# A change to a kernel

A Trainium2 kernel in raw Bass. Each change is traced through the code before it is run; then its result is given, and at the end why.

## The inputs

From the reference program:

~~~python
kernel_name = 'mk_xattn_ffn_d1_seqx_r4_10a197'
~~~

The reference program's inputs, by name, type and shape:

~~~text
x: float32 [16, 112, 256]
ctx_1024: float32 [16, 375, 256]
L0_xattn_w_sim: float32 [768]
L0_xattn_b_sim: float32 [1]
L0_xattn_W_qv: float32 [1024, 256]
L0_xattn_b_qv: float32 [256]
L0_ffn_ln1_w: float32 [4, 256]
L0_ffn_ln2_w: float32 [4, 256]
L0_ffn_wq: float32 [4, 256, 1024]
L0_ffn_wk: float32 [4, 256, 256]
L0_ffn_wv: float32 [4, 256, 256]
L0_ffn_wo: float32 [4, 1024, 256]
L0_ffn_wr: float32 [4, 256, 8]
L0_ffn_wg: float32 [4, 8, 256, 512]
L0_ffn_wu: float32 [4, 8, 256, 512]
L0_ffn_wd: float32 [4, 8, 512, 256]
~~~

## The kernel

This version passes the check below. Parts that the changes do not touch are left out, as marked.

~~~python
from contextlib import ExitStack
import concourse.bass as bass
from concourse import mybir
ALU = mybir.AluOpType
ACT = mybir.ActivationFunctionType
AX_X = mybir.AxisListType.X
F32 = mybir.dt.float32
BF16 = mybir.dt.bfloat16
U32 = mybir.dt.uint32
I32 = mybir.dt.int32
B, S, D = 16, 112, 256
CTX = 375
CR = 125
CB = CTX // CR
L, NH, NKV, HD = 4, 16, 4, 64
FF, E, TOPK = 512, 8, 2
KD = D // 128
GB = 4
GN = GB * S
# ... lines 20 to 24 left out
SLOT = 128
DECS = 5
PARTS = ((0, 9), (9, 16))
PN = max(z - a for a, z in PARTS)
WHOLE = -(-(PARTS[0][1] * S * TOPK - E * (SLOT - 1)) // SLOT)
NT = B * S * TOPK // SLOT + E - 1
# ... lines 31 to 36 left out
assert NT % 2 == 1 and WHOLE % 2 == 0
# ... lines 38 to 42 left out
C_ID, C_H = 0, 128
# ... lines 44 to 59 left out
def constants():
# ... lines 61 to 76 left out
    c[:, C_G:C_G + E] = SLOT * (WHOLE + np.arange(E))
# ... lines 78 to 84 left out
    return c
class Steps:
    def __init__(self, engine, sem, base):
        self.engine, self.sem, self.base, self.n = engine, sem, base, 0
    def __call__(self, instruction):
        self.n += 1
        instruction.then_inc(self.sem, 1)
        self.engine.wait_ge(self.sem, self.base + self.n)
def xattn_ffn(nc, x, ctx_1024, w_sim, b_sim, W_qv, b_qv, ln1_w, ln2_w, wq, wk, wv, wo, wr, wg, wu, wd, const, out):
    with ExitStack() as stack:
        def sb(name, shape, dt=F32):
            return stack.enter_context(nc.sbuf_tensor(name, shape, dt))
        def sem(name):
            return stack.enter_context(nc.semaphore(name))
# ... lines 99 to 104 stand in the diff
        wd_s = arena[:, 16384:24576]
        at = [0]
        def part(width, p=128):
            at[0] += width
            assert at[0] <= 24576
            return arena[0:p, at[0] - width:at[0]]
        dec = [part(CB * D, CR).rearrange("p (c d) -> p c d", c=CB) for _ in range(DECS)]
        decT = part(KD * CTX).rearrange("p (k j) -> p k j", k=KD)
        enc = part(B * D, S).rearrange("p (b d) -> p b d", b=B)
        encT = part(8 * KD * S).rearrange("p (b k i) -> p b k i", b=8, k=KD)
        hqT = part(4 * KD * S).rearrange("p (b k i) -> p b k i", b=4, k=KD)
        ehT = part(4 * KD * S).rearrange("p (b k i) -> p b k i", b=4, k=KD)
        e3T = part(KD * S).rearrange("p (k i) -> p k i", k=KD)
        attn = [part(CTX + 1, S) for _ in range(2)]
# ... lines 119 to 137 left out
        QKW = KD * (NH + NKV) * HD
        qk = sb("qk", [128, QKW + 10 * TN])
        q_flat = [qk[:, c * QKW:c * QKW + 8 * TN] for c in range(2)]
        qT = [q.rearrange("p (n t) -> p n t", n=8) for q in q_flat]
        k_flat = [qk[:, c * QKW + 8 * TN:c * QKW + 10 * TN] for c in range(2)]
        keys = [k.rearrange("p (x t) -> p x t", x=2) for k in k_flat]
        raw = qk[:, 0:KD * (NH + NKV) * HD].rearrange("p (k n) -> p k n", k=KD)
        xe = [sb(f"xe{u}", [128, D])[:, :] for u in range(2)]
        res_l = qk[0:S, 0:B * D].rearrange("p (b d) -> p b d", b=B)
        v_s = sb("v_s", [S, GB, NKV * HD])
        parena = sb("parena", [128, NH * S])
        prob = parena[0:S, :].rearrange("q (n k) -> q n k", n=NH)
        tarena = sb("tarena", [128, NKV * GN])
        probT = tarena[0:S, :].rearrange("k (n t) -> k n t", n=NKV)
# ... lines 152 to 161 stand in the diff
        cst = sb("cst", [128, C_END])
        ident = cst[:, C_ID:C_ID + 128]
        rows_b = sb("rows_b", [128, 2, S], BF16)
        causal_b = sb("causal_b", [128, 2, S], BF16)
        low_b = sb("low_b", [S, S], BF16)
        ones_b = sb("ones_b", [S, S], BF16)
        ln1T = sb("ln1T", [128, L + 1, KD])
        ln2T = sb("ln2T", [128, L, KD])
        wr_s = sb("wr_s", [128, L, KD, E])
        wsT = sb("wsT", [128, 3, KD])
        bsim = sb("bsim", [S, 1])
        lg = sb("lg", [S, 2, E])
        top = sb("top", [S, B, 8])
        idx = sb("idx", [S, B, 8], U32)
# ... lines 176 to 193 left out
        tef = sb("tef", [1, NK - WHOLE, 2 * E])
        tes = sb("tes", [1, NK - WHOLE])
        tew = sb("tew", [1, NK - WHOLE])
# ... lines 197 to 199 left out
        rsum = sb("rsum", [S, 2, NH])
        rrec = sb("rrec", [S, NH])
        gate = sb("gate", [S, 2, PN])
        er = sb("er", [128, 2, 2])
        g_tmp = sb("g_tmp", [S, GB + PN])
        ms1, r1 = sb("ms1", [S, GB]), sb("r1", [S, GB])
        ms2, r2 = sb("ms2", [S, B]), sb("r2", [S, PN])
        xsq = sb("xsq", [S, 2, D], BF16)
        ps = stack.enter_context(nc.psum_tensor("ps", [128, 8, 512], F32))
        ld_const, ld_const2, ld_xw, ld_ln = sem("ld_const"), sem("ld_const2"), sem("ld_xw"), sem("ld_ln")
        ld_dec = [sem(f"ld_dec{i}") for i in range(DECS)]
        ld_x = [sem(f"ld_x{i}") for i in range(4)]
        ld_wq = sem("ld_wq")
        ld_wo, ld_wv, ld_mw, ld_raw, aw_ready = (sem(n) for n in ("ld_wo", "ld_wv", "ld_mw", "ld_raw", "aw_ready"))
# ... lines 214 to 219 stand in the diff
        scattered = [sem(f"scattered{i}") for i in range(2)]
        c_bf, z_ready = sem("c_bf"), sem("z_ready")
        enc_ready, xT_done, decT_ready, encT_ready, e3_ready = (sem(n) for n in ("enc_ready", "xT_done", "decT_ready", "encT_ready", "e3_ready"))
        sim_done, max_ready, exp_done, rec_ready, attn_ready, aT_done, aT_ready, hq_done, hq_ready = (sem(n) for n in (
            "sim_done", "max_ready", "exp_done", "rec_ready", "attn_ready", "aT_done", "aT_ready", "hq_done", "hq_ready"))
        bt_top, bt_exp, bt_row, bt_col, hc_ready, wm_ready = (sem(n) for n in (
            "bt_top", "bt_exp", "bt_row", "bt_col", "hc_ready", "wm_ready"))
        eh_ready, xb_ready, p_done, r_ready, x_ready = (sem(n) for n in ("eh_ready", "xb_ready", "p_done", "r_ready", "x_ready"))
        p_v, p_qk, p_sc, p_pt, p_ot, p_wo, p_t2, p_lg, p_t1, p_rt = (sem(n) for n in (
            "p_v", "p_qk", "p_sc", "p_pt", "p_ot", "p_wo", "p_t2", "p_lg", "p_t1", "p_rt"))
        a_v, a_exp, a_pt, a_ot, a_sq1, a_xn1, a_t1, a_sq2, a_t2, a_rt = (sem(n) for n in (
            "a_v", "a_exp", "a_pt", "a_ot", "a_sq1", "a_xn1", "a_t1", "a_sq2", "a_t2", "a_rt"))
        d_rope, d_max, d_norm, d_wo, d_lg, d_x, d_yr, d_oh, d_rt, d_pos, d_te, d_out, d_gate = (sem(n) for n in (
# ... lines 233 to 239 stand in the diff
        ZP = 112
        zero = tarena[0:ZP, 0:5 * DX].rearrange("p (r d) -> p r d", r=5)
        rows = ZP * 5
        ZERO_STORES = HROWS // rows
        assert HROWS % rows == 0
        block = stack.enter_context(nc.Block())
        def bc(ap, axis, shape):
            return ap.unsqueeze(axis).to_broadcast(shape)
        def alone(engine):
            engine.sem_inc(passed, 1)
        def score_bank(b, p):
            return 2 * p if b else 2 - 2 * p
        def heads(b, p):
            n = score_bank(b, p)
            return ps[0:S, n:n + 2, 0:GN].rearrange("q n (h k) -> q n h k", k=S)
        @block.sync
        def _(sp):
# ... lines 257 to 279 left out
            sp.dma_start(ln1T[:, L, :], ln1_w[0].rearrange("(p k) -> p k", k=KD)).then_inc(ld_ln, 16)
            sp.dma_start(ln2T[:, :, :], ln2_w.rearrange("l (p k) -> p l k", k=KD)).then_inc(ld_ln, 16)
            sp.dma_start(wr_s[:, :, :, :], wr.rearrange("l (p k) e -> p l k e", k=KD)).then_inc(ld_ln, 16)
            def layer_of(a, l):
                return a[l] if isinstance(l, int) else a[bass.ds(l, 1)].rearrange("a r c -> (a r) c")
            def raw_weights(l):
                for w, c0, c1 in ((wq, 0, NH * HD), (wk, NH * HD, (NH + NKV) * HD)):
                    sp.dma_start(raw[:, :, c0:c1], layer_of(w, l).rearrange("(p k) n -> p k n", k=KD)).then_inc(ld_raw, 16)
            def value_weights(l):
                sp.dma_start(wv_s[:, :, :], layer_of(wv, l).rearrange("(p k) n -> p k n", k=KD)).then_inc(ld_wv, 16)
            def out_weights(l, piece):
                j, p = piece // 2, piece % 2
                quarter = layer_of(wo, l).rearrange("(p j i d) n -> j d p i n", p=2, j=2, i=4)[j]
                sp.dma_start(wo_s[64 * j:64 * j + 64, 4 * p:4 * p + 4, :], quarter[:, p]).then_inc(ld_wo, 16)
# ... lines 294 to 304 stand in the diff
            load_dec(7)
            load_dec(8)
            value_weights(0)
            for piece in range(4):
                load_dec(9 + piece)
                out_weights(0, piece)
            for b in range(13, B):
                load_dec(b)
            sp.wait_ge(st_zero, ZERO_STORES * 16)
            for u in range(2):
                sp.dma_start(sorted_y[u:u + 1, :], zero[u:u + 1, 0, 0:D]).then_inc(st_ye[u], 16)
            sp.wait_ge(r_ready, B)
            sp.dma_start(res_d, res).then_inc(st_res, 16)
            sp.wait_ge(x_ready, B)
            def layer_io(l, last):
# ... lines 320 to 325 left out
                def load_tile(T, u, peeled=False):
                    if not peeled:
                        sp.wait_ge(m_r, l * NT + T - 1)
                        alone(sp)
                    for c in range(4):
                        src = sorted_x[bass.ds((NT - 1) * SLOT - T * SLOT, SLOT), 64 * c:64 * c + 64]
                        sp.dma_start(xe[u][32 * c:32 * c + 32, :].rearrange("j (r x) -> j r x", r=4),
                                     src.rearrange("(r j) x -> j r x", r=4)).then_inc(ld_xe[u], 16)
                def load_factors(T, u, peeled=False):
                    if not peeled:
                        sp.wait_ge(m_h, l * NT + T - 1)
                        alone(sp)
                    sp.dma_start(er[:, u, :], sorted_x[bass.ds((NT - 1) * SLOT - T * SLOT, SLOT), D + 1:D + 3]).then_inc(ld_er[u], 16)
                def store_tile(T, u):
                    sp.wait_ge(m_y, l * NT + T + 1)
                    sp.dma_start(sorted_y[bass.ds(T * SLOT, SLOT), :], ye[u]).then_inc(st_ye[u], 16)
# ... lines 342 to 372 left out
                for i in range(2, WHOLE // 2 - 1):
                    pair(i)
                sp.wait_ge(scattered[1], (l + 1) * 16 * (B - PARTS[0][1]) * TOPK)
                alone(sp)
                with sp.Fori(WHOLE // 2 - 1, NT // 2 - 1) as i:
# ... lines 378 to 392 left out
        def _(pool):
            pool.memset(tarena[:, :], 0.0).then_inc(z_ready, 1)
# ... lines 395 to 399 left out
            assert ZERO_FROM >= 0
            eps = Steps(pool, g_eps, 0)
            def norm_factors(out, var, at=0):
                width = var.shape[-1]
                alone(pool)
# ... lines 405 to 420 left out
            def arrange_weights(n):
                pool.wait_ge(ld_raw, n * 16 * 2)
                alone(pool)
                for k in range(KD):
                    for h in range(2):
                        for a in range(2):
                            for p in range(2):
                                src = raw[:, k, 0:NH * HD].rearrange("x (p j i h a d) -> x p h a i j d", p=2, j=2, i=4, h=2, a=2)[:, p, h, a]
                                dst = wqk_s[:, k, 2 + 4 * p:6 + 4 * p, :].rearrange("x i (j a h d) -> x h a i j d", j=2, a=2, h=2)[:, h, a]
                                pool.tensor_copy(dst, src)
                            src = raw[:, k, NH * HD:(NH + NKV) * HD].rearrange("x (p j h a d) -> x h a p j d", p=2, j=2, h=2, a=2)[:, h, a]
                            dst = wqk_s[:, k, 0:2, :].rearrange("x p (j a h d) -> x h a p j d", j=2, a=2, h=2)[:, h, a]
                            last = pool.tensor_copy(dst, src)
                last.then_inc(aw_ready, 1)
            def gather(l, b):
                if b >= 2:
                    pool.wait_ge(d_yr, l * B + b - 1)
                alone(pool)
                for k in range(TOPK):
                    pool.indirect_dma_start(
                        out=y_in[:, b % 2, k, :], out_offset=None,
                        in_=sorted_y[0:FIRST * SLOT, :] if b < PARTS[0][1] else sorted_y,
                        in_offset=bass.IndirectOffsetOnAxis(ap=pos[:, b, k:k + 1], axis=0)).then_inc(gathered[b % 2], 16)
# ... lines 444 to 477 left out
            def scatter(h, b):
                for k in range(TOPK):
                    pool.indirect_dma_start(
                        out=sorted_x if h == 0 else sorted_x[0:HROWS - WHOLE * SLOT, :],
                        out_offset=bass.IndirectOffsetOnAxis(ap=pos_x[:, b, k:k + 1], axis=0),
                        in_=x_sb[:, b, :], in_offset=None).then_inc(scattered[h], 16)
            def scatter_first(l, a, z):
                if a == 0:
                    pool.wait_ge(d_pos, l * 2 + 1)
                    alone(pool)
                for b in range(a, z):
                    scatter(0, b)
            def move_rows(l):
# ... lines 491 to 493 left out
                alone(pool)
# ... lines 495 to 507 left out
            for i in range(-4, B + 4):
# ... lines 509 to 524 left out
                if ZERO_FROM <= i < B:
                    n = i - ZERO_FROM
                    pool.dma_start(sorted_x[rows * n:rows * n + rows, :].rearrange("(r p) d -> p r d", p=ZP), zero).then_inc(st_zero, 16)
# ... lines 528 to 540 left out
            for b in range(PARTS[0][1], B):
                i = b - PARTS[0][1]
                for k in range(TOPK):
                    pool.indirect_dma_start(
                        out=y_late[i][:, k, :], out_offset=None, in_=sorted_y,
                        in_offset=bass.IndirectOffsetOnAxis(ap=pos[:, b, k:k + 1], axis=0)).then_inc(late[i], 16)
        @block.tensor
        def _(pe):
            pe.wait_ge(ld_const, 16)
            def turn(b):
                pe.wait_ge(ld_dec[b % DECS], (b // DECS + 1) * 16)
                for k in range(KD):
                    for c in range(CB):
                        last = pe.transpose(ps[:, k, c * CR:c * CR + CR],
                                            dec[b % DECS][:, c, :].rearrange("p (m k) -> p k m", k=KD)[:, k], ident[0:CR, 0:CR])
                    last.then_inc(xT_done, 1)
                pe.wait_ge(enc_ready, b + 1)
                for k in range(KD):
                    last = pe.transpose(ps[:, 2, k * S:k * S + S],
                                        enc[:, b, :].rearrange("p (m k) -> p k m", k=KD)[:, k], ident[0:S, 0:S])
# ... lines 561 to 569 left out
            def batt_rows(m):
                pe.wait_ge(max_ready, 4 * m + 4)
                return pe.transpose(ps[0:2, 4, BT_ROW:BT_ROW + S], simmax[:, 2 * m:2 * m + 2], ident[0:S, 0:S])
            def batt_columns(m):
# ... lines 574 to 576 left out
                return pe.transpose(ps[0:S, 4, BT_COL:BT_COL + 2], batt_row, ident[0:2, 0:2])
# ... lines 578 to 585 left out
            def turn_attn(b):
                pe.wait_ge(attn_ready, b + 1)
                for c in range(CB):
                    last = pe.transpose(ps[0:CR, 4, c * S:c * S + S], attn[b % 2][:, c * CR:c * CR + CR], ident[0:S, 0:S])
# ... lines 590 to 616 left out
            def norm_turn(l, g, k, bank, at):
                if k == 0:
                    pe.wait_ge(a_xn1, l * B + 2 * g + 2)
                for u in range(2):
                    last = pe.transpose(ps[:, bank, at + u * S:at + u * S + S],
                                        xn1[:, u, :].rearrange("p (m k) -> p k m", k=KD)[:, k], ident[0:S, 0:S])
# ... lines 623 to 654 left out
            def layer(l, last_layer):
                def turn_probs(b, unit):
# ... lines 657 to 661 left out
                    for i in range(4):
                        last = pe.transpose(ps[0:S, 4 + j, i * S:i * S + S], prob[:, p * 8 + j * 4 + i, :], ident[0:S, 0:S])
# ... lines 664 to 675 left out
                def turn_x(b):
                    pe.wait_ge(d_wo, l * B + b + 1)
                    for k in range(KD):
                        last = pe.transpose(ps[:, 7, k * S:k * S + S],
                                            x_sb[:, b, 0:D].rearrange("p (m k) -> p k m", k=KD)[:, k], ident[0:S, 0:S])
# ... lines 681 to 687 left out
                def out_project(b, p):
                    pe.wait_ge(a_ot, l * 32 + 2 * b + p + 1)
                    for i in range(4):
                        last = pe.matmul(ps[0:S, 6, 0:D], oT[:, p, i * S:i * S + S], wo_s[:, 4 * p + i, :],
                                         start=(p == 0 and i == 0), stop=(p == 1 and i == 3))
                    if p:
                        last.then_inc(p_wo, 1)
                def count_rows(h, bank):
                    pe.wait_ge(d_oh, l * 2 + h + 1)
                    N = (PARTS[h][1] - PARTS[h][0]) * TOPK
                    out_w = (N + 1) * E
                    hot = oh_b[h][:, :, :].rearrange("p a e -> p (a e)")
                    pe.matmul(ps[0:S, bank, RANKS:RANKS + out_w], ones_b[:, :], hot[:, 0:out_w], start=True, stop=False)
                    for n in range(2, N + 1):
                        pe.matmul(ps[0:S, bank, RANKS + n * E:RANKS + out_w], ones_b[:, :], hot[:, E:E + out_w - n * E],
                                  start=False, stop=False)
                    pe.matmul(ps[0:S, bank, RANKS:RANKS + out_w], low_b[:, :], hot[:, E:E + out_w], start=False, stop=True).then_inc(p_rt, 1)
                wr_l = wr_s[:, bass.ds(l, 1), :, :].rearrange("p a k e -> p (a k) e")
                def up(T, u, e, w, bank, done):
                    for k in range(KD):
# ... lines 708 to 727 stand in the diff
                    return pe.value_load(tile_e[0:1, bass.ds(T, 1)], min_val=0, max_val=E - 1)
                def early_turns(T):
                    n = l + 1
                    if T == AHEAD + 3:
                        pe.wait_ge(d_rt, l * 2 + 2)
                        for k in range(KD):
                            norm_turn(n, 0, k, 7, k * TN)
                    if T == AHEAD + 7:
                        norm_turn(n, 1, 0, 5, 256)
                    if T == AHEAD + 8:
                        pe.wait_ge(a_t1, n * B + 3)
                        norm_turn(n, 1, 1, 5, 256)
                def early_heads(T):
                    n, m = l + 1, T - AHEAD - 3
# ... lines 742 to 748 left out
                def iteration(b):
                    g, odd = b // 2, b % 2
                    more = g + 1 < NP
                    if b:
# ... lines 753 to 766 left out
                        if b == B - 1:
                            pe.wait_ge(ld_mw, (l + 1) * 16 * 3 * E)
                            pe.wait_ge(d_te, l * 2 + 1)
                            e0, e1 = expert_of(0), expert_of(1)
# ... lines 771 to 776 left out
                    else:
# ... lines 778 to 780 left out
                        elif more:
                            heads_of(l, g + 1, 2, 0)
                        else:
                            pe.wait_ge(m_xT, l * NT + 1)
                            up(0, 0, e0, wg_s, 0, m_g)
# ... lines 786 to 794 left out
                    elif odd:
                        up(0, 0, e0, wu_s, 1, m_u)
# ... lines 797 to 803 left out
                    else:
                        pe.wait_ge(a_exp, l * 32 + 2 * b + 2)
                        if odd:
                            pe.wait_ge(m_xT, l * NT + 2)
                            up(1, 1, e1, wg_s, 2, m_g)
                    if b == RANK_STEP:
                        count_rows(0, 3)
                    if b == 0:
                        pe.wait_ge(moe_done, l + 1)
                    if not odd:
                        pe.wait_ge(a_v, l * NP + g + 1)
                    if odd and g + 2 < NP:
                        pe.wait_ge(a_pt, l * 64 + b * 4 + 3)
                        for k in range(KD):
                            norm_turn(l, g + 2, k, 4, k * TN)
                    weigh(b)
                def tile(T, u, n, first=False, early=False, end=False, count=False):
                    e = expert_of(T)
                    if not first:
# ... lines 823 to 829 stand in the diff
                    if early:
                        early_turns(T)
                    up(T, u, e, wu_s, 2 * u + 1, m_u)
                    if first:
                        turn_x(B - 1)
# ... lines 835 to 842 stand in the diff
                    tile(i * 2, 0, i + 1)
# ... lines 844 to 850 stand in the diff
                tile(2, 0, 2, count=True)
                tile(3, 1, 3)
                for i in range(2, WHOLE // 2):
                    pair(i)
                pe.wait_ge(d_te, l * 2 + 2)
                alone(pe)
                with pe.Fori(WHOLE // 2, AHEAD // 2) as i:
# ... lines 858 to 867 stand in the diff
                if i >= 3:
                    project(i - 3, 0)
                if i >= 0:
                    if i % 2 == 0:
                        if i:
                            contexts(i // 2 - 1)
                        batt_rows(i // 2)
                    else:
                        batt_columns(i // 2)
                    turn_attn(i)
                if i + 2 < B:
                    turn(i + 2)
                if i >= 3:
# ... lines 881 to 911 left out
        def _(act):
# ... lines 913 to 926 left out
            def normalise(b, out):
                act.wait_ge(factors_ready[out], b + 1)
                src, dst, done = (res[:, b, :], x_sb[:, b, 0:D], x_ready) if out else (x_sb[:, b, 0:D], enc[:, b, :], enc_ready)
                act.activation(dst, src, ACT.Identity, bias=shift[out][:, b:b + 1], scale=rstd[out][:, b:b + 1]).then_inc(done, 1)
# ... lines 931 to 966 left out
            def copy_in(l, g, k, bank, at, turned=2):
                act.wait_ge(p_t1, l * B + 2 * g + turned)
                if not isinstance(l, int):
                    alone(act)
                scale = ln1T[:, l, k:k + 1] if isinstance(l, int) else ln1T[:, bass.ds(l, 1), k]
# ... lines 972 to 984 left out
            def layer(l, last_layer):
# ... lines 986 to 988 left out
                def copy_outputs(b, p):
                    act.wait_ge(p_ot, l * 32 + 2 * b + p + 1)
                    act.activation(oT[:, p, :], ps[:, 6 + p, 0:GN], ACT.Copy).then_inc(a_ot, 1)
# ... lines 992 to 997 left out
                def copy_out(b):
                    act.wait_ge(p_t2, l * B + b + 1)
                    alone(act)
                    for k in range(KD):
                        last = act.activation(x2T[:, k, :], ps[:, 7, k * S:k * S + S], ACT.Copy,
                                              scale=ln2T[:, bass.ds(l, 1), k])
                    last.then_inc(a_t2, 1)
                def gate_exponents(h):
                    act.wait_ge(d_gate, l * 2 + h + 1)
                    n = PARTS[h][1] - PARTS[h][0]
                    act.activation(gate[:, 1, 0:n], gate[:, 0, 0:n], ACT.Exp).then_inc(a_rt, 1)
                def scale_tile(T, u):
                    act.wait_ge(m_r, l * NT + T + 1)
                    alone(act)
                    for k in range(KD):
                        last = act.activation(xeT[u][:, k, :], xeT[u][:, k, :], ACT.Copy, scale=ln2T[:, bass.ds(l, 1), k])
                    last.then_inc(m_xT, 1)
                def tanh(T, u, n):
                    act.wait_ge(m_g, l * NT + T + 1)
                    act.wait_ge(ld_er[u], l * 16 * TILES[u] + n * 16)
                    if not (isinstance(T, int) and T == 0):
# ... lines 1019 to 1028 stand in the diff
                        copy_outputs(b - 1, 0)
                        copy_outputs(b - 1, 1)
                    if not odd and 0 < g < NP - 1:
                        for k in range(KD):
                            copy_in(l, g + 1, k, 4, k * TN)
                    if b + LEAD - 1 < B:
                        square_in(l, b + LEAD - 1)
                    if b:
                        exponents(l, b, 0)
                        exponents(l, b, 1)
                    else:
                        for u in range(2):
                            act.wait_ge(st_ye[u], l * 16 * TILES[u] + 16)
                    if not odd:
# ... lines 1043 to 1060 left out
                def early(T, place):
                    n, at = l + 1, T - AHEAD
# ... lines 1063 to 1071 left out
                        if at == 2:
                            norm_in(n, 0)
                        if at == 3:
                            square_in(n, 2)
                        if at == 4:
                            square_in(n, 3)
                        if at == 5:
                            norm_in(n, 1)
                        if at == 7:
                            copy_in(n, 1, 0, 5, 256, 1)
                        if at == 8:
                            copy_in(n, 1, 1, 5, 256)
                def tile(T, u, n, first=False, ahead=False, end=False):
                    tanh(T, u, n)
# ... lines 1086 to 1099 stand in the diff
                copy_outputs(B - 1, 1)
                copy_hidden(0)
                tile(1, 1, 1, first=True)
                tile(2, 0, 2)
                tile(3, 1, 2)
                gate_exponents(1)
                with act.Fori(2, AHEAD // 2) as i:
                    tile(i * 2, 0, i + 1)
                    tile(i * 2 + 1, 1, i + 1)
                for T in range(AHEAD, NT):
                    tile(T, T % 2, T // 2 + 1, ahead=not last_layer, end=(T == NT - 1))
                if not last_layer:
                    exponents(l + 1, 0, 0, 0, 2)
                copy_hidden(NT - 1)
                if not last_layer:
                    exponents(l + 1, 0, 0, 2, 8)
                    exponents(l + 1, 0, 1)
            act.dma_start(dec[0], ctx_1024[0].rearrange("(c p) d -> p c d", p=CR)).then_inc(ld_dec[0], 16)
            for i in range(-4, B):
                if i >= 1:
                    copy_hq(i - 1)
                if i >= 1 and i % 2:
                    batt_exponents(i // 2)
                if 0 <= i + 3 < B:
# ... lines 1124 to 1126 left out
                if i >= 0:
# ... lines 1128 to 1130 left out
                    elif i:
# ... lines 1132 to 1170 left out
        def _(dve):
            step = Steps(dve, dx, 0)
            def spread_of(src, b, out):
                if b:
                    dve.wait_ge(var_ready[out], b)
                alone(dve)
                step(dve.bn_stats(stats[out], src))
                alone(dve)
# ... lines 1179 to 1232 left out
            def combine(step, l, b):
                rows = [y_in[:, b % 2, k, :] for k in range(TOPK)]
                if l == L and b >= PARTS[0][1]:
                    dve.wait_ge(late[b - PARTS[0][1]], 16 * TOPK)
                    rows = [y_late[b - PARTS[0][1]][:, k, :] for k in range(TOPK)]
# ... lines 1238 to 1240 left out
                step(dve.scalar_tensor_tensor(out=row, in0=rows[0], scalar=wts[:, b, 0:1], in1=row, op0=ALU.mult, op1=ALU.add))
                dve.scalar_tensor_tensor(out=row, in0=rows[1], scalar=wts[:, b, 1:2], in1=row,
# ... lines 1243 to 1247 left out
            def rotate(step, l, g, m, bank, between=None):
# ... lines 1249 to 1252 left out
                if m == 0 and not (isinstance(l, int) and l == 0 and g == 0):
# ... lines 1254 to 1258 left out
                alone(dve)
                dve.stream_shuffle(rope[m % 2][:, :], ps[:, bank, 0:GN], [(i + 16) % 32 for i in range(32)]).then_inc(step.sem, 1)
                step.n += 1
                dve.tensor_tensor(tokens(out_c), tokens(ps[:, bank, 0:GN]), bc(cst[:, C_COS:C_COS + S], 1, [128, GB, S]), ALU.mult)
                dve.wait_ge(step.sem, step.base + step.n)
                ins = dve.tensor_tensor(tokens(rope[m % 2][:, :]), tokens(rope[m % 2][:, :]),
                                        bc(cst[:, C_SIN:C_SIN + S], 1, [128, GB, S]), ALU.mult)
                if m == 0:
                    if between and g > 1:
                        ins.then_inc(step.sem, 1)
                        step.n += 1
                        between(2 * g - 3)
                        dve.wait_ge(step.sem, step.base + step.n)
# ... lines 1272 to 1280 left out
            def layer(l, last_layer):
# ... lines 1282 to 1295 left out
                def top_two(b):
                    dve.wait_ge(d_lg, l * B + b + 1)
                    alone(dve)
                    step(dve.max(top[:, b, :], lg[:, b % 2, :]))
                    alone(dve)
# ... lines 1301 to 1335 left out
                def starts_of_first():
# ... lines 1337 to 1339 left out
                    fit = tef[:, 0:WHOLE, 0:E]
                    step(dve.tensor_tensor(fit, bc(ends[0:1, 0, :], 1, [1, WHOLE, E]),
                                           bc(cst[0:1, C_T:C_T + WHOLE], 2, [1, WHOLE, E]), ALU.is_le))
                    step(dve.tensor_reduce(tes[:, 0:WHOLE], fit, AX_X, ALU.add))
                    dve.tensor_copy(tile_e[:, 0:WHOLE], tes[:, 0:WHOLE]).then_inc(d_te, 1)
# ... lines 1345 to 1350 left out
                def place_first(part):
# ... lines 1352 to 1362 left out
                    step(dve.tensor_scalar(far, rank, float(WHOLE * SLOT), float(E * SLOT), ALU.is_ge, ALU.mult))
# ... lines 1364 to 1387 left out
                def experts_of_later():
                    T = NK - WHOLE
                    step(dve.tensor_tensor(tef[:, :, :], bc(ends[0:1, :, :].rearrange("p a e -> p (a e)"), 1, [1, T, 2 * E]),
                                           bc(cst[0:1, C_T + WHOLE:C_T + NK], 2, [1, T, 2 * E]), ALU.is_le))
# ... lines 1392 to 1394 left out
                    dve.tensor_scalar(tile_e[:, WHOLE + E:NT], tes[:, :], float(E - 1), None, ALU.min).then_inc(d_te, 1)
# ... lines 1396 to 1406 left out
                def turn_tile(T, u, n):
                    dve.wait_ge(ld_xe[u], l * 64 * TILES[u] + n * 64)
                    if not (isinstance(T, int) and T < 2):
                        dve.wait_ge(m_u, l * NT + T - 1)
                    alone(dve)
                    dve.transpose(xeT[u][:, :, :].rearrange("p k (r j) -> p k r j", r=4),
                                  xe[u].rearrange("p (r i k) -> p k r i", r=4, k=KD)).then_inc(m_r, 1)
# ... lines 1414 to 1460 left out
                        turn_tile(0, 0, 1)
                        turn_tile(1, 1, 1)
                    if l == 0 and b == 0:
                        dve.wait_ge(x_ready, B)
                        dve.sem_inc(d_x, B - LEAD)
                        dve.sem_inc(d_yr, B - LEAD)
                    if b == RANK_STEP:
                        copy_ranks(0, 3)
                        tiles_of_first()
                    if b == RANK_STEP + 1:
                        place_first(0)
                def hidden(T, u):
                    inner = Steps(dve, dm, l * NT + T)
# ... lines 1474 to 1481 stand in the diff
                    dve.tensor_copy(ye[u], ps[:, 6, u * D:u * D + D]).then_inc(m_y, 1)
                def finish(b):
                    combine(step, L, b)
                    step(dve.tensor_scalar(x_sb[:, b, 0:D], x_sb[:, b, 0:D], CLIP, -CLIP, ALU.min, ALU.max))
                    if b % GB == 0:
                        dve.wait_ge(ld_res, 16 * (b // GB + 1))
                    dve.tensor_tensor(x_sb[:, b, 0:D], x_sb[:, b, 0:D], res_l[:, b, :], ALU.add).then_inc(d_out, 1)
                def early(T):
                    n, at = l + 1, T - AHEAD
                    if 3 <= at < 3 + LOADS:
                        rotate(step, n, 0, at - 3, 7)
                    if at < LEAD:
# ... lines 1494 to 1499 stand in the diff
                        take_logits(B - 1)
                        top_two(B - 1)
                        choose(1)
# ... lines 1503 to 1509 stand in the diff
                hidden(0, 0)
                turn_tile(2, 0, 2)
                add_attention(B - 1)
                tile(1, 1, 1, first=True)
                factors(1)
                tile(2, 0, 1, count=True)
                place_second()
                tile(3, 1, 2)
                tile(4, 0, 2)
                experts_of_later()
                tile(5, 1, 3)
                gates(1)
                alone(dve)
                with dve.Fori(3, AHEAD // 2) as i:
                    pair(i)
                for T in range(AHEAD, NT - 1):
                    tile(T, T % 2, T // 2 + T % 2)
                    if last_layer and T > AHEAD:
                        finish(T - AHEAD - 1)
# ... lines 1529 to 1534 stand in the diff
                if not last_layer:
                    maxima(step, l + 1, 0, 1)
                copy_result(NT - 1, 0, NT // 2 + 1)
                if last_layer:
                    for b in range(NT - 2 - AHEAD, B):
                        finish(b)
                else:
                    dve.wait_ge(m_y, (l + 1) * NT)
                    dve.sem_inc(moe_done, 1)
                    assert step.n == (DVE_LAYER if l else DVE_FIRST), step.n
            def startup():
                dve.wait_ge(ld_const2, 16)
                dve.wait_ge(z_ready, 4)
                dve.tensor_copy(tile_e[:, WHOLE:WHOLE + E], cst[0:1, C_E:C_E + E])
# ... lines 1549 to 1583 left out
            mix_weights(B - 2)
            maxima(turns, 0, 0, 0)
            mix_weights(B - 1)
            add_rows(B - 2)
            maxima(turns, 0, 0, 1)
            add_rows(B - 1)
            dve.sem_inc(moe_done, 1)
            assert turns.n == DVE_LEAD
            for l in range(L):
                layer(l, l == L - 1)
RANKS = 256
OUT_PIECES = ((0, 4), (4, 8), (8, 12), (12, 14), (14, 15), (15, 16))
BT_ROW, BT_COL, BT_HC = 3 * S, 4 * S, 4 * S + 2
X_PIECES = ((0, 1), (1, 4), (4, 8), (8, B))
# ... lines 1598 to 1603 stand in the diff
        "L0_ffn_wd"]
def kernel(**inputs):
    import numpy as _np
    import concourse.bacc as _bacc
    from concourse import mybir as _mybir
    from concourse.bass_utils import run_bass_kernel_spmd as _run
    nc = _bacc.Bacc("TRN2", target_bir_lowering=False, num_devices=1)
    arrays, args = {}, []
    given = {name: _np.ascontiguousarray(inputs[name]) for name in _INS}
    given["constants"] = constants()
    for name, a in given.items():
        arrays[f"in_{name}_dram"] = a
        args.append(nc.dram_tensor(f"in_{name}_dram", a.shape, _mybir.dt.from_np(a.dtype), kind="ExternalInput").ap())
    args.append(nc.dram_tensor("out_0_dram", (B, S, D), _mybir.dt.float32, kind="ExternalOutput").ap())
# ... lines 1618 to 1620 left out
~~~

## The check

Each version is built for the chip and then run in the instruction-level simulator with its race detector on. The run must end, and the outputs must be finite and agree with the reference within bounds. A version can fail by a data race, a semaphore race, a deadlock, NaN or inf, wrong values, a read of memory that it has not written, or a refusal by the build. The simulator fills memory that was never written with NaN and refuses most reads of bytes that still belong to an earlier tile. The race detector takes semaphore waits and drains, with what follows from them, as order. Queue order serves between TensorE's matmuls and transposes, except in the row-tile case below; on another engine it does not order a compute instruction's write after an earlier compute instruction's read, whatever the distance. It also counts as data races, when nothing orders them, two engines on one PSUM bank and 32-partition quadrant, reads included; two matmuls from different row tiles of one tiling mode into one bank and quadrant; and two Pool instructions in which different Q7 cores both read or both write the same 16 partitions, the cores being counted from each operand's start partition. A wait on an engine's compute instruction covers its earlier compute instructions. Most reads of SBUF or PSUM bytes last written under another tensor's name are refused, padding included.

## Change 1, to the kernel above

~~~diff
--- before.py
+++ after.py
@@ -99,6 +99,7 @@
         sorted_x = nc.dram_tensor("sorted_x", [HROWS, DX], F32, kind="Internal").ap()
         sorted_y = nc.dram_tensor("sorted_y", [HROWS, D], F32, kind="Internal").ap()
         res_d = nc.dram_tensor("res_d", [S, B, D], F32, kind="Internal").ap()
+        hid_d = [nc.dram_tensor(f"hid_d{u}", [2, 128, 4, 64], F32, kind="Internal").ap() for u in range(2)]
         arena = sb("arena", [128, 3 * E * KD * FF])
         wg_s = arena[:, 0:8192]
         wu_s = arena[:, 8192:16384]
@@ -152,10 +153,12 @@
         y_late = [arena[0:S, i * TOPK * D:(i + 1) * TOPK * D].rearrange("p (k d) -> p k d", k=TOPK) for i in range(B - PARTS[0][1])]
         xeT = [sb(f"xeT{u}", [128, KD, SLOT]) for u in range(2)]
         th = parena[:, 1024:1536]
-        hid = [parena[:, 512:1024], tarena[:, 0:512]]
-        hidT = tarena[:, 512:1024].rearrange("p (c t) -> p c t", c=4)
+        hid = parena[:, 512:1024]
+        hidB = [tarena[:, 0:512], parena[:, 0:512]]
         ye = [tarena[:, 1024 + 256 * u:1280 + 256 * u] for u in range(2)]
         oT = sb("oT", [128, 2, GN])
+        hidG = [tarena[:, 512:1024], oT[:, :, :].rearrange("p a n -> p (a n)")[:, 0:512]]
+        hidT = hidG[0].rearrange("p (c t) -> p c t", c=4)
         rope = [sb(f"rope{i}", [128, GN]) for i in range(2)]
         xn1 = sb("xn1", [S, 2, D])
         x2T = sb("x2T", [128, KD, S])
@@ -214,6 +217,8 @@
         ld_xe = [sem(f"ld_xe{i}") for i in range(2)]
         ld_er = [sem(f"ld_er{i}") for i in range(2)]
         st_ye = [sem(f"st_ye{i}") for i in range(2)]
+        st_hid = [sem(f"st_hid{i}") for i in range(2)]
+        ld_hid = [sem(f"ld_hid{i}") for i in range(2)]
         st_res, st_zero, st_out, ld_res = sem("st_res"), sem("st_zero"), sem("st_out"), sem("ld_res")
         gathered = [sem(f"gathered{i}") for i in range(2)]
         late = [sem(f"late{b}") for b in range(PARTS[0][1], B)]
@@ -233,7 +238,7 @@
             "d_rope", "d_max", "d_norm", "d_wo", "d_lg", "d_x", "d_yr", "d_oh", "d_rt", "d_pos", "d_te", "d_out", "d_gate"))
         m_g, m_u, m_th, m_dn, moe_done = (sem(n) for n in ("m_g", "m_u", "m_th", "m_dn", "moe_done"))
         m_xT, m_tanh, m_hT = (sem(n) for n in ("m_xT", "m_tanh", "m_hT"))
-        m_r, m_h, m_y = (sem(n) for n in ("m_r", "m_h", "m_y"))
+        m_r, m_h, m_y, m_z = (sem(n) for n in ("m_r", "m_h", "m_y", "m_z"))
         dv, dm, dx, passed = sem("dv"), sem("dm"), sem("dx"), sem("passed")
         g_eps, g_r1, g_r2, g_rope = (sem(n) for n in ("g_eps", "g_r1", "g_r2", "g_rope"))
         var_ready, factors_ready = ([sem(f"{n}{i}") for i in ("e", "o")] for n in ("var", "factors"))
@@ -294,11 +299,11 @@
             def expert_weights(l):
                 for e in range(E):
                     sp.wait_ge(p_wo, l * B + e + 1)
-                    for w, s, k in ((wg, wg_s, KD), (wu, wu_s, KD), (wd, wd_s, 4)):
-                        src = w[l] if isinstance(l, int) else w[bass.ds(l, 1)].rearrange("a e r c -> (a e) r c")
-                        src = src.rearrange("e (p k) n -> p e k n", k=k)
-                        sp.dma_start(s[:, 1024 * e:1024 * e + 1024].rearrange("p (k n) -> p k n", k=k),
-                                     src[:, e]).then_inc(ld_mw, 16)
+                    for w, s in ((wg, wg_s), (wu, wu_s)):
+                        sp.dma_start(s[:, 1024 * e:1024 * e + 1024].rearrange("p (k n) -> p k n", k=KD),
+                                     w[l].rearrange("e (p k) n -> p e k n", k=KD)[:, e]).then_inc(ld_mw, 16)
+                    sp.dma_start(wd_s[:, 1024 * e:1024 * e + 1024].rearrange("p (h x) -> p h x", h=2),
+                                 wd[l].rearrange("e (h p w) n -> p e h (w n)", h=2, w=2)[:, e]).then_inc(ld_mw, 16)
             load_dec(5)
             load_dec(6)
             raw_weights(0)
@@ -708,20 +713,27 @@
                         last = pe.matmul(ps[:, bank, :], xeT[u][:, k, :], w[:, bass.ds(e * 1024 + k * 512, 512)],
                                          start=(k == 0), stop=(k == KD - 1))
                     last.then_inc(done, 1)
-                def turn_hidden(T, u):
+                def turn_hidden(T):
+                    n = l * (EARLY + 1) + min(T, EARLY)
                     pe.wait_ge(m_h, l * NT + T + 1)
-                    if not (isinstance(T, int) and T == 0):
-                        pe.wait_ge(m_hT, l * NT + T)
+                    if T:
+                        pe.wait_ge(m_hT, n)
                     for c in range(4):
                         last = pe.transpose(ps[:, 4, c * SLOT:c * SLOT + SLOT],
-                                            hid[u].rearrange("p (m c) -> p c m", c=4)[:, c], ident)
+                                            hid.rearrange("p (h m w) -> p h w m", h=2, w=2)[:, c // 2, c % 2], ident)
                     last.then_inc(m_th, 1)
-                def down(T, u, e):
-                    pe.wait_ge(m_hT, l * NT + T + 1)
+                def down(T, u, n, e):
+                    if n is None:
+                        pe.wait_ge(m_hT, l * (EARLY + 1) + min(T, EARLY) + 1)
+                        rows = hidT
+                    else:
+                        pe.wait_ge(ld_hid[u], l * HID * 16 + n * 16)
+                        rows = hidG[u].rearrange("p (h t w) -> p h w t", h=2, w=2)
                     if not (isinstance(T, int) and T == 0):
                         pe.wait_ge(m_y, l * NT + T)
                     for c in range(4):
-                        last = pe.matmul(ps[:, 6, u * D:u * D + D], hidT[:, c, :], wd_s[:, bass.ds(e * 1024 + c * D, D)],
+                        chunk = rows[:, c, :] if n is None else rows[:, c // 2, c % 2, :]
+                        last = pe.matmul(ps[:, 6, u * D:u * D + D], chunk, wd_s[:, bass.ds(e * 1024 + c * D, D)],
                                          start=(c == 0), stop=(c == 3))
                     last.then_inc(m_dn, 1)
                 def expert_of(T):
@@ -823,7 +835,8 @@
                         pe.wait_ge(m_xT, l * NT + T + 1)
                         pe.wait_ge(m_h, l * NT + T - 1)
                         up(T, u, e, wg_s, 2 * u, m_g)
-                        turn_hidden(T - 1, 1 - u)
+                        if isinstance(T, int) and T <= EARLY:
+                            turn_hidden(T - 1)
                     if count:
                         pe.wait_ge(d_lg, (l + 1) * B)
                         count_rows(1, 7)
@@ -835,8 +848,12 @@
                     if early:
                         early_heads(T)
                     if early and end:
+                        pe.wait_ge(m_h, l * NT + NT - 1)
                         scores(l + 1, 0, 0)
-                    down(T - 1, 1 - u, expert_of(T - 1))
+                    if isinstance(T, int) and T <= EARLY:
+                        down(T - 1, 1 - u, None, expert_of(T - 1))
+                    elif not (isinstance(T, int) and T == EARLY + 1):
+                        down(T - 2, u, n - 1 - u - EARLY // 2, expert_of(T - 2))
                     if first:
                         route_logits(B - 1)
                 def pair(i):
@@ -844,7 +861,7 @@
                     tile(i * 2 + 1, 1, i + 2)
                 for b in range(B):
                     iteration(b)
-                turn_hidden(0, 0)
+                turn_hidden(0)
                 for p in range(2):
                     out_project(B - 1, p)
                 tile(1, 1, 2, first=True)
@@ -858,10 +875,11 @@
                     pair(i)
                 for T in range(AHEAD, NT):
                     tile(T, T % 2, (T + 1) // 2 + 1, early=not last_layer, end=(T == NT - 1))
-                turn_hidden(NT - 1, 0)
+                down(NT - 2, 1, HID, expert_of(NT - 2))
+                turn_hidden(NT - 1)
                 if not last_layer:
                     scores(l + 1, 0, 1)
-                down(NT - 1, 0, expert_of(NT - 1))
+                down(NT - 1, 0, None, expert_of(NT - 1))
             for i in range(-2, B):
                 if i + 1 >= 0 and i + 1 < B:
                     similar(i + 1)
@@ -1019,10 +1037,29 @@
                         act.wait_ge(m_h, l * NT + T)
                     act.activation(th, ps[:, 2 * u, :], ACT.Tanh, scale=er[:, u, 0:1]).then_inc(m_tanh, 1)
                 def copy_hidden(T):
-                    act.wait_ge(m_th, l * NT + T + 1)
-                    if not (isinstance(T, int) and T == 0):
-                        act.wait_ge(m_dn, l * NT + T)
+                    act.wait_ge(m_th, l * (EARLY + 1) + min(T, EARLY) + 1)
+                    if T:
+                        act.wait_ge(m_dn, l * NT + (T if T < EARLY else T - 1))
                     act.activation(hidT, ps[:, 4, :].rearrange("p (c t) -> p c t", c=4), ACT.Copy).then_inc(m_hT, 1)
+                def store_hidden(T, u, n):
+                    act.wait_ge(m_z, l * 2 * HID + T - EARLY + 1)
+                    alone(act)
+                    if not (isinstance(T, int) and T < EARLY + 2):
+                        act.wait_ge(ld_hid[u], l * HID * 16 + n * 16)
+                        alone(act)
+                    for r in range(4):
+                        act.dma_start(hid_d[u][:, :, r, :].rearrange("h (c i) x -> i (h c) x", c=4),
+                                      hidB[u][32 * r:32 * r + 32, :].rearrange("i (g x) -> i g x", g=8)).then_inc(st_hid[u], 16)
+                def load_hidden(T, u, n):
+                    act.wait_ge(st_hid[u], l * HID * 64 + n * 64 + 64)
+                    alone(act)
+                    if isinstance(T, int) and T < EARLY + 2:
+                        act.wait_ge(m_dn, l * NT + EARLY)
+                    else:
+                        act.wait_ge(m_dn, l * NT + T - 1)
+                    alone(act)
+                    act.dma_start(hidG[u].rearrange("p (h x) -> p h x", h=2),
+                                  hid_d[u].rearrange("h p r x -> p h (r x)")).then_inc(ld_hid[u], 16)
                 def iteration(b):
                     g, odd = b // 2, b % 2
                     if b:
@@ -1086,14 +1123,18 @@
                     if first:
                         copy_out(B - 1)
                         square_out(B - 1)
+                    elif isinstance(T, int) and T <= EARLY:
+                        copy_hidden(T - 1)
                     else:
-                        copy_hidden(T - 1)
+                        load_hidden(T - 1, 1 - u, n - 2 + u - EARLY // 2)
                     if ahead:
                         early(T, 0)
                     if not end:
                         scale_tile(T + 1, 1 - u)
                     if ahead:
                         early(T, 1)
+                    if not (isinstance(T, int) and (T < EARLY or end)):
+                        store_hidden(T, u, n - 1 - EARLY // 2)
                 for b in range(B):
                     iteration(b)
                 copy_outputs(B - 1, 0)
@@ -1474,8 +1515,14 @@
                     dve.wait_ge(m_tanh, l * NT + T + 1)
                     inner(dve.scalar_tensor_tensor(out=th, in0=th, scalar=1.0, in1=ps[:, 2 * u, :], op0=ALU.add, op1=ALU.mult))
                     dve.wait_ge(m_u, l * NT + T + 1)
-                    dve.scalar_tensor_tensor(out=hid[u], in0=th, scalar=er[:, u, 1:2], in1=ps[:, 2 * u + 1, :],
+                    dve.scalar_tensor_tensor(out=hid, in0=th, scalar=er[:, u, 1:2], in1=ps[:, 2 * u + 1, :],
                                              op0=ALU.mult, op1=ALU.mult).then_inc(m_h, 1)
+                def blocks(T, u, n):
+                    dve.wait_ge(m_h, l * NT + T + 1)
+                    if not (isinstance(T, int) and T < EARLY + 2):
+                        dve.wait_ge(st_hid[u], l * HID * 64 + n * 64)
+                    dve.transpose(hidB[u].rearrange("p (g j w) -> p g w j", g=8, w=2),
+                                  hid.rearrange("p (g i w) -> p g w i", g=8, w=2)).then_inc(m_z, 1)
                 def copy_result(T, u, n):
                     dve.wait_ge(m_dn, l * NT + T + 1)
                     dve.wait_ge(st_ye[u], l * 16 * TILES[u] + n * 16)
@@ -1494,6 +1541,8 @@
                         rows_in(step, n, at)
                 def tile(T, u, n, first=False, count=False):
                     hidden(T, u)
+                    if not (isinstance(T, int) and T < EARLY):
+                        blocks(T, u, n - u - EARLY // 2)
                     if not (isinstance(T, int) and T + 2 >= NT):
                         turn_tile(T + 2, u, n - u + 2)
                     if first:
@@ -1503,7 +1552,10 @@
                     if count:
                         copy_ranks(1, 7)
                         tiles_of_second()
-                    copy_result(T - 1, 1 - u, n)
+                    if isinstance(T, int) and T <= EARLY:
+                        copy_result(T - 1, 1 - u, n)
+                    elif not (isinstance(T, int) and T == EARLY + 1):
+                        copy_result(T - 2, u, n - u)
                 def pair(i):
                     tile(i * 2, 0, i)
                     tile(i * 2 + 1, 1, i + 1)
@@ -1529,6 +1581,7 @@
                     if not last_layer:
                         early(T)
                 hidden(NT - 1, 0)
+                copy_result(NT - 3, 0, NT // 2)
                 if not last_layer:
                     maxima(step, l + 1, 0, 0)
                 copy_result(NT - 2, 1, NT // 2)
@@ -1598,6 +1651,9 @@
 HEAD_STEP = B - LOADS
 RANK_STEP = PARTS[0][1] + 1
 AHEAD = NT - 9
+EARLY = 4
+HID = (NT - 1 - EARLY) // 2
+assert EARLY % 2 == 0 and EARLY + 2 <= WHOLE
 assert AHEAD > FIRST and AHEAD % 2 == 0
 _INS = ["x", "ctx_1024", "L0_xattn_w_sim", "L0_xattn_b_sim", "L0_xattn_W_qv", "L0_xattn_b_qv", "L0_ffn_ln1_w",
         "L0_ffn_ln2_w", "L0_ffn_wq", "L0_ffn_wk", "L0_ffn_wv", "L0_ffn_wo", "L0_ffn_wr", "L0_ffn_wg", "L0_ffn_wu",
~~~

### Trace

**Step 1, the hunks in order.**
- `hid_d`: two new DRAM scratch tensors [2,128,4,64], internal and not initialised at declaration.
- Aliases: one `hid` (parena 512:1024), `hidB` (tarena 0:512, parena 0:512), `hidG` (tarena 512:1024, oT 0:512). `hidT` is a view of `hidG[0]`.
- New semaphores `st_hid[2]`, `ld_hid[2]`, `m_z`.
- `expert_weights`: wd now arrives in an (h p w) row layout.
- PE: `turn_hidden` only for early tiles and the last. `down` has two sources. `tile` uses `down(T-1)` up to T=4, nothing at 5, `down(T-2)` after. New tail.
- ACT: `copy_hidden` counts changed; new `store_hidden` and `load_hidden`; `tile` chooses between copy and load.
- DVE: single `hid`, new `blocks`, delayed `copy_result`.
- Constants `EARLY = 4`, `HID`.

**Step 2, constants.** NT = 16·112·2/128 + 7 = 35. WHOLE = ceil((2016 − 1016)/128) = 8. AHEAD = 26. HID = (35−1−4)//2 = 15. Tiles 4..33 are 30 tiles, 15 for each u. `EARLY + 2 <= WHOLE` is 6 ≤ 8, so the assert holds. The PE-turned tiles are 0,1,2,3 and 34, five per layer, matching `l * (EARLY + 1)`.

**Step 3, the weight and hidden layout.** Is the new column order consistent? `blocks` takes hid[32r+j, 64g+2i+w] to hidB[32r+i, 64g+2j+w]. The store places it at hid_d[h, 32c+i, r, 2j+w] with g = 4h+c. The load gives hidG[p, h, r, 2j+w], and `"p (h t w) -> p h w t"` reads t = 32r+j. The feature is 256h+2p+w, the same as wd's `"e (h p w) n -> p e h (w n)"` and `turn_hidden`'s `"p (h m w)"`. In the store, h steps 128 rows and c steps 32, so (h c) merges with 128 = 4·32. The layout is sound. The transpose works in SBUF on 32×32 blocks, which the Trainium skill's VectorE page allows.

**Step 4, the single `hid`.** Can `hidden(1)` overwrite it while PE transposes tile 0? `hidden` writes after `dve.wait_ge(m_u, l * NT + T + 1)`. PE issues `turn_hidden(0)` before tile 1's `up(T, u, e, wu_s, 2 * u + 1, m_u)`, so m_u = 2 covers the transposes. The same holds at tiles 2, 3 and 4. For block tiles, `blocks(T)` reads `hid`, ACT's `store_hidden` waits on m_z, and ACT's later tanh gives the m_tanh that `hidden(T+1)` waits for. That write after read is ordered.

**Step 5, which tiles are Python integers on each engine?** The choice is `isinstance(T, int) and T <= EARLY`.
- PE: `tile(1,...)`, `tile(2,...)`, `tile(3,...)`, then `for i in range(2, WHOLE // 2)` gives T = 4..7 as integers, and `pe.Fori(WHOLE // 2, AHEAD // 2)` starts at T = 8. At T = 4 PE takes the early branch, at 5 nothing, at 6 `down(4)`. Correct.
- DVE: tiles 1..5 are integers and `dve.Fori(3, AHEAD // 2)` starts at 6. At 4 it calls `copy_result(3)`, at 5 nothing, from 6 `copy_result(T-2)`. Correct. `blocks` runs for 4..33.
- ACT: `tile(1, 1, 1, first=True)`, `tile(2, 0, 2)`, `tile(3, 1, 2)`, then `with act.Fori(2, AHEAD // 2) as i:` with `tile(i * 2, 0, i + 1)`. Its first tile is T = 4, as a loop value and not an integer.

Could the diff have altered that loop? Its lines are printed and not marked as standing in the diff. The hunk offsets also agree: the hunk 1086→1123 adds four lines, and the next starts at 1474→1515. The loop start stays 2.

**Step 6, ACT at T = 4.** `elif isinstance(T, int) and T <= EARLY` is false for a loop value. So the `else` branch runs: `load_hidden(T - 1, 1 - u, n - 2 + u - EARLY // 2)` with n = 3, u = 0, that is load_hidden(3, 1, −1).
- `act.wait_ge(st_hid[u], l * HID * 64 + n * 64 + 64)` is 0 in layer 0 and is met at once.
- Not an integer, so `act.wait_ge(m_dn, l * NT + T - 1)` waits for 2, met after down(1).
- The DMA then reads `hid_d[1]`, which nothing has stored (the first store there is tile 5's), into `hidG[1]`, and raises ld_hid[1] by 16. The values are unwritten DRAM, NaN in this simulator.

**Step 7, who copies hidden tile 3?** ACT calls are `copy_hidden(0)` explicitly, `copy_hidden(1)` in tile 2, `copy_hidden(2)` in tile 3, and `copy_hidden(NT - 1)` after the loops. `copy_hidden(3)` is never issued, so m_hT reaches only 3 before ACT's tail.

PE tile 4: `turn_hidden(3)` waits m_h ≥ 4 and m_hT ≥ 3, both reachable. Then up(4) completes, and `down(3, 1, None, ...)` waits `m_hT, l * (EARLY + 1) + min(T, EARLY) + 1` = 4. PE stops there.

ACT finishes tile 4: `scale_tile(5)` gets m_r, `store_hidden(4)` waits m_z ≥ 1, which DVE's `blocks(4)` supplies. ACT's tile 5 then waits `m_g, l * NT + T + 1` = 6. Tile 5's gate matmul comes after PE's blocked down(3), so m_g stays at 5. DVE tile 4 waits in `copy_result(3)` for m_dn ≥ 4, which only down(3) gives. The cycle is closed: PE needs ACT's tail copy, and ACT needs PE's tile 5. No schedule escapes it.

**Step 8, the other regular trips.** ACT T = 5: load_hidden(4, 0, 0) waits st_hid[0] ≥ 64, right. T = 6 gives load_hidden(5, 1, 0), also right. The second round's store for tile 6 waits ld_hid[0] ≥ 16, right. On u = 1 the stray load would make ld_hid[1] one step early, so tile 7's store and PE's down(5) could go too soon, but execution does not reach them.

**Step 9, the tail.** `load_hidden(33)` in ACT tile 34 waits st_hid[1], so hidB[1] is free before `exponents(l + 1, ...)` writes prob. `copy_hidden(34)` waits m_dn = 33, which covers down(32), the last reader of hidG[0]. These close.

**Step 10, weighing.** Two faults share one root, the ACT loop starting at 4. One is the stray read of unwritten `hid_d[1]`; a plain DMA copy merely carries those bytes into oT, and no compute instruction consumes them before the stop. The other is the missing fourth m_hT increment, which halts PE, ACT and DVE in layer 0 on every schedule. Should the simulator object to the DMA's source itself, that would show earlier, as an unwritten read. The forecast is a hang at `down(3)`.

Verdict before the run: it deadlocks (chance of passing: 3 in 100).

### Result

The version produced NaN or inf.

~~~text
NonfiniteError: hid_d1 has 65536 nan elements, 100%
~~~

## Trying a fix

Steps 5 and 6 found it: ACT's loop starts at T = 4 as a loop value, so `load_hidden(3, 1, -1)` reads `hid_d[1]` before any store; the message's `hid_d1` has all 2·128·4·64 = 65536 elements NaN. Tiles 4 and 5 need integer calls, which also restore step 7's `copy_hidden(3)`.

~~~diff
--- before.py
+++ after.py
@@ -1145,5 +1145,7 @@
                 tile(3, 1, 2)
                 gate_exponents(1)
-                with act.Fori(2, AHEAD // 2) as i:
+                tile(4, 0, 3)
+                tile(5, 1, 3)
+                with act.Fori(3, AHEAD // 2) as i:
                     tile(i * 2, 0, i + 1)
                     tile(i * 2 + 1, 1, i + 1)
~~~

Tile 4 now issues `copy_hidden(3)`, tile 5 loads tile 4 with count 0, and both first stores skip the `ld_hid` wait. The loop from T = 6 continues with n = 4, so its first load waits for 64 on `st_hid[1]` and its first store for 16 on `ld_hid[0]`. Five m_hT increments per layer match PE. The remaining risk is a race hidden until now in the store and load path or in left-out code. Chance of passing: 82 in 100.

The patched version passed the check.

The run confirms that tiles 4 and 5 as Python integers are enough to pass; the patched version was not run on a chip. The patch cures the fault, and the DRAM round trip for tiles 4 to 33 stays. Only two tiles leave ACT's loop and are now written out. It removes the stray read and the missing `copy_hidden(3)` together, so neither was tested alone. The check asked for no other edit.

## Why change 1 failed

The deciding rule is the check's: memory that was never written is NaN, and the message shows that the source of a DMA is tested too. Before the change these lines were safe because ACT's `tile` called `copy_hidden(T - 1)` for integers and loop values alike, so where `act.Fori` began did not choose the path.

On a chip (not run), by the code's counts PE would wait for ever for `m_hT` = 4, so the kernel would hang.

The trace in hindsight. Step 10 went wrong. It set the unwritten read of step 6 aside with "a plain DMA copy merely carries those bytes into oT, and no compute instruction consumes them before the stop". That assumed, unchecked, that only compute operands are tested, though the step's last lines did allow that an objection to the DMA's source would show earlier. The check's text lists "NaN or inf" and "a read of memory that it has not written", without exempting DMA.

The order was visible too. ACT issues the load after `tanh` of tile 4 and before `scale_tile(5)`; PE meets the waits for `m_g` of 5 and `m_dn` of 2 before it reaches down(3), while the hang needs PE to arrive at `down(3, 1, None, ...)` and every queue to stop. The load depends on nothing in the cycle, so it is met first on every schedule.

The hang of step 7 follows from the same loop start and the printed counts, but no run shows it. Step 8's remark on `ld_hid[1]` holds.

To carry over. When a change picks code paths by `isinstance(T, int)`, list for every engine which tiles are Python integers and which are loop values. If one slip yields both an unwritten DMA read and a hang, rank the read first where its waits are already met.
